# A change to a kernel

A Trainium2 kernel in raw Bass. Each change is traced through the code before it is run; then its result is given, and at the end why.

## The inputs

From the reference program:

~~~python
kernel_name = 'mk_xattn_ffn_d2_seqx_r8_1f17cd'
~~~

The reference program's inputs, by name, type and shape:

~~~text
x: float32 [8, 128, 512]
ctx_4096: float32 [8, 128, 512]
mask_1x1xSxS2_ff0: float32 [1, 1, 128, 128]
L0_xattn_Wq: float32 [512, 512]
L0_xattn_bq: float32 [512]
L0_xattn_Wk: float32 [512, 512]
L0_xattn_bk: float32 [512]
L0_ffn_W: float32 [512, 512]
L0_ffn_b: float32 [512]
L0_ffn_A: float32 [64, 512]
L0_ffn_B: float32 [512, 64]
L0_ffn_gate_w: float32 [4, 512]
L0_ffn_gate_b: float32 [4]
L1_xattn_q_proj_w: float32 [4096, 512]
L1_xattn_k_proj_w: float32 [1024, 512]
L1_xattn_v_proj_w: float32 [1024, 512]
L1_xattn_o_proj_w: float32 [512, 4096]
L1_xattn_q_norm_w: float32 [128]
L1_xattn_k_norm_w: float32 [128]
L1_ffn_gate_w: int32 [512, 1792]
L1_ffn_gate_z: int32 [4, 1792]
L1_ffn_gate_s: float32 [4, 1792]
L1_ffn_up_w: int32 [512, 1792]
L1_ffn_up_z: int32 [4, 1792]
L1_ffn_up_s: float32 [4, 1792]
L1_ffn_down_w: int32 [1792, 512]
L1_ffn_down_z: int32 [14, 512]
L1_ffn_down_s: float32 [14, 512]
~~~

## The kernel

This version passes the check below. Parts that the changes do not touch are left out, as marked.

~~~python
from contextlib import ExitStack
import concourse.bass as bass
from concourse import mybir
F32 = mybir.dt.float32
F32R = mybir.dt.float32r
I32 = mybir.dt.int32
ALU = mybir.AluOpType
ACT = mybir.ActivationFunctionType
AX_X = mybir.AxisListType.X
P = 128
T = 8
HALF = T // 2
D = 512
KT = D // P
TOK = T * P
NKV = 8
REP = 4
RANKS = (8, 16, 32, 64)
# ... lines 19 to 27 left out
WQ0, WKEY, WFFN, WVAL = 12, 16, 24, 28
WGRP = 36
# ... lines 30 to 33 left out
STEPS = NKV * T
DONE = T + STEPS
BODY = 2 * T
def cross_attention_ffn(nc, x, ctx, ctxT, wk0, wq0, bqk, wkey, wffn, wval, agT, bTb, gate_b, norm_w, mask,
                        wqo, ffn_w, ffn_z, ffn_s, out):
    with ExitStack() as stack:
        def sb(name, shape, dt=F32):
            return stack.enter_context(nc.sbuf_tensor(name, shape, dt))
        def sem(name):
            return stack.enter_context(nc.semaphore(name))
        resid = sb("resid", [P, T, D])
        xnT_hi = sb("xnT_hi", [P, KT, TOK], F32R)
        xnT_lo = sb("xnT_lo", [P, KT, TOK], F32R)
        split = sb("split", [P, 4, 2 * KT * D], F32R)
        kv = sb("kv", [P, 2 * T * KT * 2 * P])
        raw = sb("raw", [P, 2, D])
        tb = sb("tb", [P, 2 * D])
        land = sb("land", [P, 2, 2 * D])
        headT = sb("headT", [P, D])
# ... lines 53 to 59 left out
        ident = sb("ident", [P, P])
        mask_sb = sb("mask_sb", [P, P])
        mhalf = sb("mhalf", [P, T])
        eps = sb("eps", [P, T])
        eps_sum = sb("eps_sum", [P, REP])
        bias = sb("bias", [P, 2 * KT])
        nw = sb("nw", [P, 2])
        wqk = sb("wqk", [P, 1])
# ... lines 68 to 75 left out
        ssq = sb("ssq", [P, 2, REP])
        msq = sb("msq", [P, 2, REP])
        rms = sb("rms", [P, 4, REP])
        nmax = sb("nmax", [P, T])
        rsum = sb("rsum", [P, T])
        rinv = sb("rinv", [P, T])
        sc = sb("sc", [P, T, NR])
# ... lines 83 to 88 stand in the diff
            return raw[:, i, :] if i < 2 else land[:, 1, (i - 2) * D:(i - 1) * D]
        QUART = KT * TOK
        q0T = kv[:, 0:QUART].rearrange("p (m n) -> p m n", m=KT)
        k0T = kv[:, QUART:2 * QUART].rearrange("p (m n) -> p m n", m=KT)
        ctxn = kv[:, 2 * QUART:3 * QUART].rearrange("p (b n) -> p b n", b=T)
        xnT32 = kv[:, 3 * QUART:4 * QUART].rearrange("p (m n) -> p m n", m=KT)
        o = 2 * QUART
        hs = kv[:, o:o + T * RMAX].rearrange("p (b n) -> p b n", b=T)
        hmT = kv[0:RMAX + 1, o + T * RMAX:o + T * RMAX + TOK]
# ... lines 98 to 104 stand in the diff
        def unit_raw(par, which):
            a = (2 * par + which) * UW
            return kv[:, a:a + UW]
        def gated(par):
            a = 4 * UW + par * TOK
            return kv[:, a:a + TOK]
        accT = kv[:, 2 * QUART:3 * QUART].rearrange("p (c n) -> p c n", c=KT)
        upped, tmp_a, tmp_b, tmp_c = (kv[:, 3 * QUART + k * TOK:3 * QUART + (k + 1) * TOK] for k in range(4))
        hidden = tb[:]
        def unit_w(par, part):
            return split[:, 1 - par, part * D:(part + 1) * D]
        def unit_h(par, part):
            a = (2 * par + part) * TOK
            return split[:, 2:4, :].rearrange("p b n -> p (b n)")[:, a:a + TOK]
        def wbuf(b, part):
            return split[:, b, part * KT * D:(part + 1) * KT * D].rearrange("p (m n) -> p m n", m=KT)
        def ctxT_half(h, part):
            return wbuf(2 + h, part)
# ... lines 123 to 129 stand in the diff
                k, h = c // 3, c % 3 - 1
                if h < 0:
                    return wbuf(0, part)[:, k, :]
                return ctxT_half(h, part)[:, k, :]
            if c < WKEY:
                return wbuf(1, part)[:, c - WQ0, :]
            if c < WFFN:
                return wbuf((c - WKEY) // KT, part)[:, c % KT, :]
            if c < WVAL:
                return wbuf(0, part)[:, c - WFFN, :]
            if c < WGRP:
                return wbuf(1 - (c - WVAL) // KT, part)[:, c % KT, :]
            g, k = divmod(c - WGRP, 2 * KT)
            return wbuf((WQ_BUF if k < KT else WO_BUF)[g % 2], part)[:, k % KT, :]
        def chunk_raw(c):
            if c < FIRST:
                return kv[:, 3 * QUART + c * D:3 * QUART + (c + 1) * D]
            return raw_slot(c % RING)
        p0T = (headT, prob)
        def as32(ap):
            return ap.bitcast(F32)
        def heads(ap):
            return ap.rearrange("p (h n) -> p h n", h=REP)
        def over(col, n):
            return col.unsqueeze(2).to_broadcast([P, col.shape[1], n])
        def tile(t):
            return slice(t * P, (t + 1) * P)
# ... lines 157 to 166 stand in the diff
            return land[:, c % 2, :].rearrange("p (b s h a) -> p b s h a", b=KT, s=2, h=REP)[:, :, which]
        def by_head(ap):
            return ap.rearrange("p (h b a) -> p b h a", h=REP, b=KT)
        pair = [stack.enter_context(nc.psum_tensor(f"pair{i}", [P, 2 * D], F32)) for i in range(4)]
        bank = [pair[i // 2][:, i % 2 * D:(i % 2 + 1) * D] for i in range(8)]
# ... lines 172 to 178 left out
        s_wqk = sem("wqk_ready")
# ... lines 180 to 192 left out
        s_xlo = sem("ln_lo")
# ... lines 194 to 201 left out
        s_pe0 = sem("probs0_copied")
        s_pv0 = sem("pv0")
        s_at0 = sem("attended0")
        s_ka = sem("key_product")
        s_ks = sem("key_squares")
# ... lines 207 to 214 stand in the diff
        s_one = sem("ones_row")
        s_he = sem("lora_copied")
        s_w = sem("ffn0_product")
        s_add = sem("resid_added")
# ... lines 219 to 226 left out
        s_qt = sem("q_copied")
        s_bw = sem("blocks_written")
        s_br = sem("blocks_landed")
        s_c = sem("scores")
# ... lines 231 to 268 left out
        def lo_done(eng, c):
            if isinstance(c, int) and c < WQ0 and c % 3:
                eng.wait_ge(s_loc, c - c // 3)
            elif isinstance(c, int) and c < WQ0:
                eng.wait_ge(s_lo, c // 3 + 1)
            elif isinstance(c, int) and c < WGRP + KT:
                eng.wait_ge(s_lo, c - WQ0 + KT + 1)
            elif isinstance(c, int) and c == WGRP + POOL_EARLY:
                eng.wait_ge(s_lo, WGRP + KT - WQ0 + KT + 1)
            elif isinstance(c, int) and c < WGRP + LATE:
                eng.wait_ge(s_elo, c - WGRP - KT + 1 - (c > WGRP + POOL_EARLY))
            else:
                eng.wait_ge(s_lo, c - WQ0 + KT + 1 - (LATE - KT - 1))
        def at(p, k):
            return k if p is None else BODY * p + k
# ... lines 284 to 293 left out
        LAST = UNITS - 1
# ... lines 295 to 320 left out
        def _(sp):
            def load(c, src):
                if c >= FIRST + RING:
                    lo_done(sp, c - RING)
                sp.dma_start(chunk_raw(c), src).then_inc(s_first[c] if c < FIRST else s_raw[c % RING], 16)
            for k in range(KT):
                load(3 * k, wk0[k])
                for h in range(2):
                    load(3 * k + 1 + h, ctxT[k, :, h * D:(h + 1) * D])
                if k in (1, 2):
                    half = slice(HALF * (k - 1), HALF * k)
                    sp.dma_start(resid[:, half, :], x[half].rearrange("b p d -> p b d")).then_inc(s_x[k - 1], 16)
# ... lines 333 to 348 stand in the diff
                lo_done(sp, WGRP + n - (2 if n >= KT + 2 else KT))
                sp.dma_start(raw[:, n % 2, :], wqo[n]).then_inc(s_wq[n % 2], 16)
            def bounce_columns(c):
                return slice(0 if c < STEPS else P, 2 * P if c >= PLAG else P)
            def bounce_write(c):
                cols = bounce_columns(c)
                if c < STEPS:
                    sp.wait_ge(s_tq, c + 1)
                if c >= PLAG:
                    sp.wait_ge(s_tp, c - PLAG + 1)
                if c >= 2:
                    sp.wait_ge(s_br, 16 * (c - 1))
                for quad in range(KT):
                    rows = slice(32 * quad, 32 * (quad + 1))
                    sp.dma_start(scr[c % 2][:, :, quad, cols].rearrange("d e c -> e d c"),
                                 tb[rows, :].rearrange("e (d c) -> e d c", d=KT)[:, :, cols]).then_inc(s_bw, 16)
            def bounce_read(c):
                cols = bounce_columns(c)
                sp.wait_ge(s_bw, 16 * KT * (c + 1))
                if c >= 2:
                    sp.wait_ge(s_qt, min(c - 1, STEPS))
                if c >= PLAG + 2:
                    sp.wait_ge(s_ptl, c - PLAG - 1)
                sp.dma_start(land[:, c % 2, :].rearrange("p (b c) -> p b c", b=KT)[:, :, cols],
                             scr[c % 2].rearrange("d e b c -> (d e) b c")[:, :, cols]).then_inc(s_br, 16)
# ... lines 374 to 387 left out
            def load_part(i, par, which):
                src = (ffn_w[i], ffn_z[bass.ds(i, 1), :].to_broadcast([P, UW]))[which]
                sp.dma_start(unit_raw(par, which).bitcast(I32), src).then_inc(s_uw[par], 16)
            for j in range(-LEAD, STEPS - 2):
                step(j)
                if j in FIRST_UNITS:
                    par, which = FIRST_UNITS[j]
                    sp.wait_ge(s_c, T * -(-(par + 1) * 2 * UW // TOK))
                    load_part(par, par, which)
            with sp.Fori(0, UNITS // 2 - 1) as p:
                for u in range(2):
                    sp.wait_ge(s_uu, 2 * p + u + 1)
                    sp.wait_ge(s_ud, 2 * p + u + 1)
                    for which in range(2):
                        load_part(2 * p + u + 2, u, which)
            for t in range(T):
                by_pool = sum(k <= t for k in OUT_POOL)
                if t in OUT_POOL:
                    sp.wait_ge(s_po, by_pool)
                else:
                    sp.wait_ge(s_add, DONE + t + 1 - by_pool)
                sp.dma_start(out[t], resid[:, t, :]).then_inc(s_out, 16)
            sp.wait_ge(s_out, 16 * T)
        @block.gpsimd
        def _(pool):
            pool.memset(ident[:], 0.0).then_inc(s_const, 1)
            pool.memset(mhalf[:], -0.5).then_inc(s_const, 1)
# ... lines 415 to 417 left out
            pool.affine_select(out=ident[:], in_=ident[:], compare_op=ALU.not_equal, fill=1.0, base=0,
# ... lines 419 to 424 left out
            def ln_rstd(k, h):
                n = 2 * k + h
                first, end = LN_GROUPS[h] if k == 3 else (HALF * h, HALF * (h + 1))
                cols, size = slice(first, end), end - first
                pool.wait_ge(s_ag, T * k + end)
                pool.tensor_tensor(veps[:, cols], mv[:, cols, 1], eps[:, 0:size], ALU.add).then_inc(s_ve, 1)
                pool.wait_ge(s_ve, n + 1)
                pool.tensor_tensor(rstd[:, cols], veps[:, cols], mhalf[:, 0:size], ALU.pow).then_inc(s_rstd, 1)
            def rms_of(par, n, s_in, s_mid, s_done):
                pool.wait_ge(s_in, n)
                pool.tensor_tensor(msq[:, par, :], ssq[:, par, :], eps[:, 0:REP], ALU.add).then_inc(s_mid, 1)
                pool.wait_ge(s_mid, n)
                pool.tensor_tensor(rms[:, par, :], msq[:, par, :], mhalf[:, 0:REP], ALU.pow).then_inc(s_done, 1)
            for k in range(2):
                lo(3 * k)
            ln_rstd(0, 0)
            lo(3 * 2)
            lo(3 * 3)
            ln_rstd(0, 1)
            for c in range(WQ0, WFFN):
                lo(c)
            for m in range(2 * T):
                rms_of(m % 2, m + 1, s_ks, s_km, s_kr)
                if m in (1, 3):
                    ln_rstd(1, m // 2)
                if T + 1 <= m < T + 1 + KT:
                    lo(WFFN + m - (T + 1))
            for c in range(WVAL, WVAL + 2 * KT):
# ... lines 453 to 455 left out
            for c in range(WGRP, WGRP + KT):
                lo(c)
            def sub(i, p, cols, done):
                n, par = unit_at(p, i), i % 2
                turn = n // 2 if p is None else p + i // 2
                zero = unit_raw(par, 1)[:, cols].bitcast(I32)
                pool.wait_ge(s_uw[par], 32 * (turn + 1))
                pool.tensor_tensor(zero, unit_raw(par, 0)[:, cols].bitcast(I32), zero, ALU.subtract).then_inc(done, 1)
# ... lines 464 to 469 left out
            def hidden_lo(i, p):
                n, par = unit_at(p, i), i % 2
                pool.wait_ge(s_hh, n + 1)
                pool.tensor_tensor(unit_h(par, 1), hidden, as32(unit_h(par, 0)), ALU.subtract).then_inc(s_hl, 1)
# ... lines 474 to 493 left out
            def weight_lo(n, p):
                pool.wait_ge(s_wh, at(p, n) - KT + 1)
                pool.tensor_tensor(chunk_dst(WGRP + n, 1), raw[:, n % 2, :], as32(chunk_dst(WGRP + n, 0)),
                                   ALU.subtract).then_inc(s_lo, 1)
            def step(j, p):
# ... lines 499 to 505 left out
                if valid(j + LEAD - 1):
# ... lines 507 to 509 left out
                    pool.tensor_tensor(msq[:, i % 2, :], ssq[:, i % 2, :], eps_sum[:], ALU.add).then_inc(s_ms, 1)
# ... lines 511 to 513 left out
                    pool.tensor_tensor(rms[:, i % 4, :], msq[:, i % 2, :], mhalf[:, 0:REP], ALU.pow).then_inc(s_rr, 1)
# ... lines 515 to 577 left out
        def _(act):
            def hi(c):
# ... lines 580 to 584 left out
                act.activation(chunk_dst(c, 0), chunk_raw(c), ACT.Copy).then_inc(s_hi, 1)
            def ln_hi(k, t, keep=False):
# ... lines 587 to 589 left out
                if keep:
                    act.activation(xnT32[:, :, tile(t)], src, ACT.Copy)
                act.activation(xnT_hi[:, :, tile(t)], src, ACT.Copy).then_inc(s_xhi, 1)
            for c in range(WQ0):
# ... lines 594 to 596 left out
            hi(WQ0)
            act.wait_ge(s_small, 80)
            for n in range(4 * KT):
# ... lines 600 to 607 left out
                if 1 <= n < KT:
                    hi(WQ0 + n)
                if 2 * KT <= n < 3 * KT:
                    hi(WKEY + n - 2 * KT)
            for c in range(WKEY + KT, WFFN):
                hi(c)
            p0 = norm[:].rearrange("p a n -> p (a n)")
            for b in range(T):
                act.wait_ge(s_nm0, b // HALF + 1)
                act.activation(p0[:, tile(b)], bank[4 + b // HALF][:, tile(b % HALF)], ACT.Exp,
                               bias=nmax[:, b:b + 1], scale=SCALE0, accum_out=rsum[:, b:b + 1]).then_inc(s_ex0, 1)
            for h in range(2):
                act.wait_ge(s_pt0, HALF * (h + 1))
                act.activation(p0T[h][:], bank[h][:], ACT.Copy).then_inc(s_pe0, 1)
            def squares(src, par, s_done):
                for h in range(REP):
# ... lines 624 to 646 stand in the diff
                if c == WVAL:
                    act.wait_ge(s_ka, 2 * T)
                hi(c)
            for h in range(2):
                act.wait_ge(s_ht, HALF * (h + 1))
                act.activation(hmT[0:RMAX, h * D:(h + 1) * D], bank[4 + h][0:RMAX, :], ACT.Copy).then_inc(s_he, 1)
            act.wait_ge(s_w, T)
            for c in range(WVAL + KT, WGRP):
                hi(c)
            def copy_values(m):
                act.wait_ge(s_v, m + 1)
                vb, t = divmod(m, T)
                act.activation(val[:, t * NKV * P + vb * D:t * NKV * P + (vb + 1) * D], bank[6 + m % 2][:],
                               ACT.Copy).then_inc(s_ve1, 1)
            for m in range(T + 3):
# ... lines 662 to 664 left out
                for c in ((WGRP, WGRP + 1, WGRP + 2), (WGRP + 3,))[m - T + 1] if T - 1 <= m <= T else ():
                    hi(c)
            def weight_hi(n, p):
                turn = (n - KT) // 2 + 1 if p is None else BODY // 2 * p + (n - KT) // 2 + 1
# ... lines 669 to 676 left out
                act.activation(chunk_dst(WGRP + n, 0), raw[:, n % 2, :], ACT.Copy).then_inc(s_wh, 1)
            def step(j, p):
                def valid(k):
                    return 0 <= k and (p is not None or k < STEPS)
                if valid(j):
# ... lines 682 to 684 left out
                    act.activation(aoT_hi[:], bank[6][:], ACT.Copy).then_inc(s_ah, 1)
                if valid(j + LEAD - 1):
# ... lines 687 to 692 left out
                    for h in range(REP):
# ... lines 694 to 700 left out
                if p is not None or 0 <= j < STEPS - 10:
                    weight_hi(10 + j, p)
                if valid(j + LEAD - 1):
                    i = j + LEAD - 1
# ... lines 705 to 711 stand in the diff
                    if i >= 1 or p is not None:
                        act.wait_ge(s_e, at(p, i))
                    act.activation(vcur_hi[:], val[:, bass.ds(g * P + (i % T) * NKV * P, P)], ACT.Copy)\
                        .then_inc(s_vh, 1)
# ... lines 716 to 718 left out
                if valid(j + 2):
# ... lines 720 to 723 left out
                    act.activation(by_head(probT_hi[:]), landed(i + PLAG, 1), ACT.Copy).then_inc(s_pt, 1)
                if valid(j + 4):
# ... lines 726 to 729 left out
                    for h in range(REP):
# ... lines 731 to 733 left out
            def ready(i, p, cols, part, done):
                act.activation(unit_w(i % 2, part), unit_raw(i % 2, 1)[:, cols].bitcast(I32), ACT.Copy).then_inc(done, 1)
# ... lines 736 to 754 left out
            with act.Fori(0, STEPS // BODY - 1) as p:
                for j in range(WARM, WARM + BODY):
                    step(j, p)
            for j in range(STEPS - BODY + WARM, STEPS):
# ... lines 759 to 779 left out
            def first(h, which):
# ... lines 781 to 783 left out
                for k in range(2):
                    act.wait_ge(s_it, 2 * KT * h + KT * which + k + 1)
                    act.activation((dst, tmp)[k][:, half(h)], bank[src[k]][:], ACT.Copy,
                                   scale=gu_s[:, 0, KT * which + k:KT * which + k + 1]).then_inc(s_ta, 1)
            def silu(i, p, cols=slice(0, TOK)):
                act.activation(gated(i % 2)[:, cols], gated(i % 2)[:, cols], ACT.Silu).then_inc(s_si, 1)
            def take(i, p, pos, dst, scale):
                act.wait_ge(s_it, item(unit_at(p, i), pos))
                act.activation(dst, pair[pos % 4][:], ACT.Copy, scale=scale).then_inc(s_ta, 1)
            def hidden_hi(i, p):
                n, par = unit_at(p, i), i % 2
                act.wait_ge(s_hm, n + 2)
                act.activation(unit_h(par, 0), hidden, ACT.Copy).then_inc(s_hh, 1)
            def unit(i, p):
                n, par = unit_at(p, i), i % 2
# ... lines 799 to 851 left out
            def last_hi(h):
                act.wait_ge(s_hm, UNITS + 1 + h)
                act.activation(unit_h(LAST % 2, 0)[:, half(h)], hidden[:, half(h)], ACT.Copy).then_inc(s_hh, 1)
# ... lines 855 to 859 left out
            act.activation(tmp_b, pair[13 % 4][:], ACT.Copy, scale=down_s[:, 1 - LAST % 2, 3:4]).then_inc(s_ta, 1)
            act.wait_ge(s_ds, UNITS)
            for e, (h, c) in enumerate(((0, 0), (0, 3), (1, 0))):
# ... lines 863 to 865 left out
                act.activation((tmp_a if c == 0 else tmp_c)[:, half(h)], bank[last_bank(c, h)][:], ACT.Copy,
                               scale=down_s[:, LAST % 2, c:c + 1]).then_inc(s_ta, 1)
            for e, t in enumerate(OUT_POOL):
                act.wait_ge(s_ot, t + 1)
                act.activation(out_tmp(e), bank[out_bank(t)][:], ACT.Copy).then_inc(s_oc, 1)
        @block.vector
        def _(dve):
            def ln_tile_stats(t):
                dve.bn_stats(st[:, t, :], resid[:, t, :]).then_inc(s_st, 1)
            def ln_stats(k, h, first=None, end=None, done=0):
                first, end = HALF * h if first is None else first, HALF * (h + 1) if end is None else end
                for t in range(first + done, end):
                    ln_tile_stats(t)
                ln_aggr(k, first, end)
            def ln_aggr(k, first, end):
                for t in range(first, end):
                    dve.wait_ge(s_st, T * k + t + 1)
                    dve.bn_aggr(mv[:, t, :], st[:, t, :]).then_inc(s_ag, 1)
            def ln_norm(k, t):
                n = T * k + t
                group = [h for h, (first, _) in enumerate(LN_GROUPS) if t >= first][-1] if k == 3 else t // HALF
# ... lines 887 to 889 left out
                dve.tensor_scalar(ln_buf(k, t), resid[:, t, :], mv[:, t, 0:1], rstd[:, t:t + 1],
                                  ALU.subtract, ALU.mult).then_inc(s_xn, 1)
            def ln_lo(k, t):
                n = T * k + t
                dve.wait_ge(s_xhi, n + 1)
                dve.tensor_tensor(xnT_lo[:, :, tile(t)], ln_bank(k, t)[:].rearrange("p (m n) -> p m n", m=KT),
                                  as32(xnT_hi[:, :, tile(t)]), ALU.subtract).then_inc(s_xlo, 1)
# ... lines 897 to 910 left out
            dve.tensor_tensor(wqk[:], nw[:, 0:1], nw[:, 1:2], ALU.mult).then_inc(s_wqk, 1)
# ... lines 912 to 915 left out
            for h in range(2):
                cols = slice(HALF * h, HALF * (h + 1))
                dve.wait_ge(s_sc0, HALF * (h + 1))
                dve.tensor_reduce(rinv[:, cols], heads(bank[4 + h][:]), AX_X, ALU.max).then_inc(s_mx0, 1)
                dve.wait_ge(s_mx0, h + 1)
                dve.tensor_scalar(nmax[:, cols], rinv[:, cols], -SCALE0, None, ALU.mult).then_inc(s_nm0, 1)
            dve.wait_ge(s_nm0, 2)
            for h in range(2):
                cols = slice(HALF * h, HALF * (h + 1))
                dve.wait_ge(s_ex0, HALF * (h + 1))
# ... lines 926 to 940 stand in the diff
                                         in1=resid[:, b, :], op0=ALU.mult, op1=ALU.add).then_inc(s_at0, 1)
            for m in range(2, 2 * T + 1):
# ... lines 943 to 952 stand in the diff
                if m == 4:
                    ln_stats(1, 1, done=2)
                if m == 6:
                    dve.memset(hmT[RMAX:RMAX + 1, :], 1.0).then_inc(s_one, 1)
                if 5 <= m < 5 + T:
                    ln_lo(1, m - 5)
            for h in range(2):
                cols = slice(HALF * h, HALF * (h + 1))
                src = bank[6 + h][:, 0:HALF * (RMAX + NR)].rearrange("p (b n) -> p b n", b=HALF)
                dve.wait_ge(s_h, HALF * (h + 1))
                dve.tensor_copy(hs[:, cols, :], src[:, :, 0:RMAX])
                dve.tensor_tensor(sc[:, cols, :], src[:, :, RMAX:RMAX + NR],
# ... lines 965 to 974 left out
            for r in range(1, NR):
                rows = slice(RANKS[r - 1], RANKS[r])
                dve.tensor_tensor(hs[:, :, rows], hs[:, :, rows],
                                  ind[:, :, r - 1:r].to_broadcast([P, T, RANKS[r] - RANKS[r - 1]]), ALU.mult)\
# ... lines 979 to 993 left out
            def early_lo(n):
                dve.wait_ge(s_wh, n - KT + 1)
                dve.tensor_tensor(chunk_dst(WGRP + n, 1), raw[:, n % 2, :], as32(chunk_dst(WGRP + n, 0)),
                                  ALU.subtract).then_inc(s_elo, 1)
            def step(j, p):
                def valid(k):
                    return 0 <= k and (p is not None or k < STEPS)
                if valid(j + 3):
# ... lines 1002 to 1004 left out
                    dve.reciprocal(rinv[:, 0:REP], rsum[:, 0:REP]).then_inc(s_ri, 1)
# ... lines 1006 to 1010 left out
                if valid(j + 3):
# ... lines 1012 to 1014 left out
                    dve.transpose(blocks_of(1), split32(prob[:])).then_inc(s_tp, 1)
                if valid(j + LEAD):
# ... lines 1017 to 1020 left out
                    dve.transpose(blocks_of(0), split32(bank[i % 2][:])).then_inc(s_tq, 1)
                if valid(j + 4):
                    i = j + 4
                    n = at(p, i)
                    dve.wait_ge(s_c, n + 1)
                    dve.wait_ge(s_rr, n + 1)
                    for h in range(REP):
                        cur = bank[2 + i % 2][:, tile(h)]
# ... lines 1029 to 1064 left out
            def take(i, p, pos, dst, scale, acc, in_place=False):
                cur = pair[pos % 4][:]
# ... lines 1067 to 1070 left out
            def take_down(i, p, pos, c, first):
                n = unit_at(p, i)
                owner = n - (1 if pos > 4 else 2)
                scale = down_s[:, (i - (1 if pos > 4 else 2)) % 2, c:c + 1]
                dve.wait_ge(s_ds, owner + 1)
                if first:
                    dve.wait_ge(s_it, item(n, pos))
                    dve.tensor_scalar(accT[:, c, :], pair[pos % 4][:], scale, None, ALU.mult).then_inc(s_tv, 1)
                else:
                    take(i, p, pos, accT[:, c, :], scale, accT[:, c, :])
            def times_silu(i, cols, src, done):
                dve.tensor_tensor(hidden[:, cols], src, gated(i % 2)[:, cols], ALU.mult).then_inc(s_hm, 1)
            def unit(i, p):
                n, par = unit_at(p, i), i % 2
                g = gated(par)
                def scale(k):
# ... lines 1087 to 1111 left out
            def first_take(h, k, src, dst, in_place=False):
                which = 0 if dst is not upped else 1
                dve.wait_ge(s_it, 2 * KT * h + KT * which + k + 1)
                cur = bank[src][:]
# ... lines 1116 to 1129 left out
            g0 = gated(0)
# ... lines 1131 to 1150 left out
            def last_sum(h):
                cur = bank[2 * (10 % 4) + h][:]
# ... lines 1153 to 1155 left out
                dve.scalar_tensor_tensor(out=cur, in0=cur, scalar=gu_s[:, LAST % 2, 2 * KT - 1:2 * KT],
                                         in1=upped[:, half(h)], op0=ALU.mult, op1=ALU.add).then_inc(s_u3, 1)
# ... lines 1158 to 1170 left out
            dve.scalar_tensor_tensor(out=accT[:, 2, :], in0=pair[12 % 4][:], scalar=down_s[:, 1 - LAST % 2, 2:3],
                                     in1=accT[:, 2, :], op0=ALU.mult, op1=ALU.add).then_inc(s_tv, 1)
            dve.wait_ge(s_ds, UNITS)
            for h, c in ((0, 1), (0, 2), (1, 3), (1, 1), (1, 2)):
# ... lines 1175 to 1179 left out
                dve.scalar_tensor_tensor(out=dst, in0=bank[last_bank(c, h)][:], scalar=down_s[:, LAST % 2, c:c + 1],
                                         in1=dst, op0=ALU.mult, op1=ALU.add).then_inc(s_tv, 1)
# ... lines 1182 to 1187 left out
        def _(pe):
            def three(dst, l_hi, l_lo, r_hi, r_lo, first, last):
                pe.matmul(dst, l_hi, r_hi, start=first, stop=False)
                pe.matmul(dst, l_hi, r_lo, start=False, stop=False)
                return pe.matmul(dst, l_lo, r_hi, start=False, stop=last)
            def ln_transpose(k, t):
# ... lines 1194 to 1199 left out
                elif k == 3 and t >= HALF:
                    pe.wait_ge(s_xlo, n - 3)
                elif n >= 2 and not (k == 3 and t < HALF):
                    pe.wait_ge(s_xlo, n - 1)
                for m in range(KT):
                    done = pe.transpose(ln_bank(k, t)[:, tile(m)], ln_buf(k, t)[:, tile(m)], ident[:])
                done.then_inc(s_xt, 1)
            pe.wait_ge(s_const, 5)
            def kq0(n, k):
# ... lines 1209 to 1212 left out
                done = three(bank[KQ_BANK[n % 6]][:], wbuf(is_q, 0)[:, k, tile(m)], wbuf(is_q, 1)[:, k, tile(m)],
# ... lines 1214 to 1216 left out
            for k in range(KT):
                lo_done(pe, 3 * k)
                lo_done(pe, 3 * k + 1)
                for n in (0, 2, 4, 1, 3, 5) if k == 0 else range(6):
                    if n == 1:
                        lo_done(pe, 3 * k + 2)
# ... lines 1223 to 1227 left out
            for n in range(6, 4 * KT):
                if n == 2 * KT:
                    lo_done(pe, WKEY - 1)
                    pe.wait_ge(s_xlo, T)
# ... lines 1232 to 1238 left out
                    done = pe.matmul(bank[4 + b // HALF][:, tile(b % HALF)], q0T[:, m, tile(b)], k0T[:, m, tile(b)],
                                     start=(m == 0), stop=(m == KT - 1))
                done.then_inc(s_sc0, 1)
            def keys(m):
# ... lines 1243 to 1252 stand in the diff
            p0 = norm[:].rearrange("p a n -> p (a n)")
            for b in range(T):
                pe.wait_ge(s_ex0, b + 1)
                pe.transpose(bank[b // HALF][:, tile(b % HALF)], p0[:, tile(b)], ident[:]).then_inc(s_pt0, 1)
            keys(1)
# ... lines 1258 to 1263 stand in the diff
                          start=True, stop=True).then_inc(s_pv0, 1)
            def dense(t):
# ... lines 1266 to 1291 stand in the diff
                    c = (t % HALF) * (RMAX + NR)
                    done = pe.matmul(bank[6 + t // HALF][:, c:c + RMAX + NR], xnT32[:, k, tile(t)], ag_sb[:, k, :],
                                     start=(k == 0), stop=(k == KT - 1))
# ... lines 1295 to 1301 stand in the diff
            for t in range(T):
                pe.transpose(bank[4 + t // HALF][0:RMAX, tile(t % HALF)], hs[:, t, :], ident[:]).then_inc(s_ht, 1)
            pe.wait_ge(s_he, 1)
            pe.wait_ge(s_one, 1)
# ... lines 1306 to 1308 left out
            for t in range(HALF, T):
                pe.wait_ge(s_add, t - HALF + 1)
                dense(t)
                routed(t)
            def values(m):
                vb, t = divmod(m, T)
                if t == 0:
                    lo_done(pe, WVAL + KT * (vb + 1) - 1)
                if m >= 2:
                    pe.wait_ge(s_ve1, m - 1)
                for k in range(KT):
                    done = three(bank[6 + m % 2][:], ctxT_tile(t, 0, k), ctxT_tile(t, 1, k),
# ... lines 1321 to 1330 left out
            def first(h, which, k, b):
                product(bank[b][:], unit_w(0, which)[:, tile(k)], xnT_hi[:, k, half(h)], xnT_lo[:, k, half(h)])\
                    .then_inc(s_it, 1)
            def both(i, p, q, kind, k):
                par = i % 2
                for h in range(2):
                    if kind in "GU":
                        w, r_hi, r_lo = unit_w(par, 0 if kind == "G" else 1), xnT_hi[:, k, half(h)], xnT_lo[:, k, half(h)]
                    else:
                        w, r_hi, r_lo = unit_w(par, 2), unit_h(par, 0)[:, half(h)], unit_h(par, 1)[:, half(h)]
# ... lines 1341 to 1349 left out
            def unit(i, p):
                n = unit_at(p, i)
                for pos, (kind, k) in enumerate(ORDER):
# ... lines 1353 to 1375 left out
                    if kind == "D" and k == 0:
                        pe.wait_ge(s_ud, n)
                        pe.wait_ge(s_hl, n)
                    both(i - {"G": 0, "U": 0, "D": 1, "E": 2}[kind], p, pos % 4, kind, k)
            def step(j, p):
# ... lines 1381 to 1384 left out
                if valid(j + LEAD):
                    i = j + LEAD
                    n, t = at(p, i), i % T
                    if t == 0:
                        lo_done(pe, WGRP + n + KT - 1)
                    if i == T and p is None:
                        lo_done(pe, WGRP + LATE - 1)
                    if i < T and p is None:
                        pe.wait_ge(s_xlo, 2 * T + t + 1)
# ... lines 1394 to 1397 left out
                    for k in range(KT):
                        done = three(bank[i % 2][:], xnT_hi[:, k, tile(t)], xnT_lo[:, k, tile(t)],
                                     wbuf(b, 0)[:, k, :], wbuf(b, 1)[:, k, :], k == 0, k == KT - 1)
                    done.then_inc(s_a, 1)
                for m in VALUES_AT.get(j, ()) if p is None and j < -2 else ():
                    values(m)
# ... lines 1404 to 1416 stand in the diff
                    n = at(p, i)
                    if i == 0 and p is None:
                        pe.wait_ge(s_ve1, 2 * T - 1)
                    pe.wait_ge(s_ptl, n + 1)
# ... lines 1421 to 1423 left out
                    three(bank[6][:], vcur_hi[:], vcur_lo[:], probT_hi[:], probT_lo[:], True, True)\
# ... lines 1425 to 1430 left out
                if valid(j):
                    n, t = at(p, j), j % T
                    if t == 0:
                        lo_done(pe, WGRP + n + 2 * KT - 1)
# ... lines 1435 to 1439 left out
                    for h in range(REP):
                        done = three(bank[7][:], aoT_hi[:, tile(h)], aoT_lo[:, tile(h)],
                                     wbuf(b, 0)[:, h, :], wbuf(b, 1)[:, h, :], h == 0, h == REP - 1)
# ... lines 1443 to 1446 left out
                if p is None and j == STEPS - 2:
                    pe.wait_ge(s_ex, STEPS)
                    pe.wait_ge(s_ug, 1)
                    pe.wait_ge(s_xlo, 3 * T + HALF)
                    for k in range(KT):
                        first(0, 0, k, k)
            for j in range(-LEAD, WARM):
                step(j, None)
            with pe.Fori(0, STEPS // BODY - 1) as p:
                for j in range(WARM, WARM + BODY):
                    step(j, p)
            for j in range(STEPS - BODY + WARM, STEPS):
# ... lines 1459 to 1462 left out
            first(0, 1, 0, 6)
            ln_transpose(3, T - 2)
            for k in range(1, 3):
                pe.wait_ge(s_xlo, 3 * T + HALF + k)
                first(0, 1, k, 3 + k)
            ln_transpose(3, T - 1)
            pe.wait_ge(s_ta, 3)
            first(0, 1, 3, 6)
            pe.wait_ge(s_xlo, 4 * T)
            for k, b in enumerate((1, 2, 3, 7)):
# ... lines 1473 to 1476 left out
                first(1, 0, k, b)
            for k, b in enumerate((0, 4, 5, 6)):
# ... lines 1479 to 1484 left out
                first(1, 1, k, b)
# ... lines 1486 to 1510 left out
            for t in range(T):
# ... lines 1512 to 1516 left out
                for c in range(KT):
                    done = pe.transpose(bank[out_bank(t)][:, tile(c)], accT[:, c, tile(t)], ident[:])
                done.then_inc(s_ot, 1)
def _program(nc, shapes):
    args = {n: nc.dram_tensor(f"in_{n}_dram", s, d, kind="ExternalInput").ap() for n, s, d in shapes}
    args["out"] = nc.dram_tensor("out_0_dram", (T, P, D), F32, kind="ExternalOutput").ap()
    cross_attention_ffn(nc, **args)
def kernel(**inputs):
# ... lines 1525 to 1528 left out
    def rows(w):
        return w.T
    def blocks(w, n):
        return w.reshape(-1, P, w.shape[1] // n, n).transpose(2, 0, 1, 3)
    def units(w):
        return w.reshape(KT, P, UNITS, P).transpose(2, 1, 0, 3).reshape(UNITS, P, D)
    def unit_rows(w):
        return w.reshape(KT, UNITS, P).transpose(1, 0, 2).reshape(UNITS, D)
    laid = {
        "x": a["x"],
        "ctx": a["ctx_4096"],
        "ctxT": a["ctx_4096"].reshape(TOK, D).T.reshape(KT, P, TOK),
# ... lines 1541 to 1547 stand in the diff
            .reshape(KT, P, RMAX + NR).transpose(1, 0, 2),
        "bTb": np.concatenate([rows(a["L0_ffn_B"]), a["L0_ffn_b"][None]], 0),
        "gate_b": a["L0_ffn_gate_b"][None],
        "norm_w": np.stack([a["L1_xattn_q_norm_w"], a["L1_xattn_k_norm_w"]], 1),
        "mask": a["mask_1x1xSxS2_ff0"][0, 0],
        "wqo": np.concatenate([blocks(rows(a["L1_xattn_q_proj_w"]), D),
                               rows(a["L1_xattn_o_proj_w"]).reshape(NKV, REP, P, D)], 1).reshape(-1, P, D),
        "ffn_w": np.concatenate([units(a["L1_ffn_gate_w"]), units(a["L1_ffn_up_w"]),
                                 a["L1_ffn_down_w"].reshape(UNITS, P, D)], 2),
        "ffn_z": np.concatenate([unit_rows(a["L1_ffn_gate_z"]), unit_rows(a["L1_ffn_up_z"]),
                                 a["L1_ffn_down_z"]], 1),
        "ffn_s": np.concatenate([a["L1_ffn_gate_s"].reshape(KT, UNITS, P).transpose(2, 1, 0),
                                 a["L1_ffn_up_s"].reshape(KT, UNITS, P).transpose(2, 1, 0),
                                 a["L1_ffn_down_s"].reshape(UNITS, KT, P).transpose(2, 0, 1)], 2),
# ... lines 1562 to 1567 left out
~~~

## The check

Each version is built for the chip and then run in the instruction-level simulator with its race detector on. The run must end, and the outputs must be finite and agree with the reference within bounds. A version can fail by a data race, a semaphore race, a deadlock, NaN or inf, wrong values, a read of memory that it has not written, or a refusal by the build. The simulator fills memory that was never written with NaN and refuses most reads of bytes that still belong to an earlier tile.

## Change 1, to the kernel above

~~~diff
--- before.py
+++ after.py
@@ -83,6 +83,7 @@
         pmax = sb("pmax", [P, T, NR])
         ind = sb("ind", [P, T, NR - 1])
         scr = nc.dram_tensor("block_bounce", (2, KT, 32, KT, 2 * P), F32, kind="Internal").ap()
+        key_scr = nc.dram_tensor("key_bounce", (4, KT, 32, KT, P), F32, kind="Internal").ap()
         norm = tb[:].rearrange("p (a n) -> p a n", a=2)
         score, sq = land[:, 0, 0:D], land[:, 0, D:2 * D]
         def raw_slot(i):
@@ -98,7 +99,13 @@
         o += T * RMAX + TOK
         btb_sb = kv[0:RMAX + 1, o:o + D]
         ag_sb = kv[:, o + D:o + D + KT * (RMAX + NR)].rearrange("p (m n) -> p m n", m=KT)
-        keyT = kv[:, 0:2 * QUART]
+        def key_tile(m):
+            return kv[:, m * D:(m + 1) * D]
+        def key_columns(g, t):
+            u, h = g % 2, g // 2
+            return key_tile(u * T + t).rearrange("p (b c) -> p b c", b=KT)[:, :, h * 32:(h + 1) * 32]
+        def key_columns_at(p, u, h, t):
+            return key_tile(u * T + t).rearrange("p (b c) -> p b c", b=KT)[:, :, bass.ds(p * 32 + h * 32, 32)]
         val = kv[:, 2 * QUART:4 * QUART]
         UW = 3 * D
         GATE, UP, DOWN = (slice(k * D, (k + 1) * D) for k in range(3))
@@ -123,7 +130,8 @@
         def ctxT_tile(t, part, k):
             return ctxT_half(t // HALF, part)[:, k, (t % HALF) * P:(t % HALF + 1) * P]
         KQ_BANK = (0, 1, 2, 3, 6, 7)
-        PV_BANK = (2, 3, 4, 5)
+        PV_BANK = (2, 3, 0, 1)
+        KEY_BANK = (6, 7, 4, 5)
         WQ_BUF, WO_BUF = (1, 0), (2, 3)
         def chunk_dst(c, part):
             if c < WQ0:
@@ -157,10 +165,14 @@
         def ln_buf(k, t):
             return kv[:, 2 * QUART + t * D:2 * QUART + (t + 1) * D] if k == 3 else (headT, score)[t % 2][:]
         def ln_bank(k, t):
-            return bank[(4, 5, 0, 1, 4, 5, 7, 0)[t] if k == 3 else 4 + t % 2]
+            return bank[(4, 5, 0, 1, 4, 5, 7, 0)[t] if k == 3 else (2 if k == 1 else 4) + t % 2]
         LN_GROUPS = ((0, HALF), (HALF, HALF + 2), (HALF + 2, T - 1), (T - 1, T))
         def split32(ap):
             return ap.rearrange("p (h d e) -> p d h e", h=REP, d=KT)
+        def turned(m):
+            return tb[:, m % 2 * D:(m % 2 + 1) * D]
+        def by_block(ap):
+            return ap.rearrange("p (d h a) -> p d h a", d=KT, h=REP)
         def blocks_of(which):
             return tb[:].rearrange("p (d s h a) -> p d s h a", d=KT, s=2, h=REP)[:, :, which]
         def landed(c, which):
@@ -207,8 +219,9 @@
         s_km = sem("key_meansq")
         s_kr = sem("key_rms")
         s_kn = sem("key_normed")
-        s_kt = sem("key_transposed")
-        s_ke = sem("key_copied")
+        s_kt = sem("key_blocks_turned")
+        s_kw = [sem("key_blocks_written0"), sem("key_blocks_written1")]
+        s_kl = [sem("key_landed0"), sem("key_landed1")]
         s_h = sem("lora_down_product")
         s_rt = sem("routing_chain")
         s_ht = sem("lora_transposed")
@@ -333,16 +346,41 @@
             for dst, src in ((bias, bqk), (nw, norm_w), (mask_sb, mask), (gb, gate_b.to_broadcast([P, NR])),
                              (gds, ffn_s)):
                 sp.dma_start(dst[:], src).then_inc(s_small, 16)
-            for c in range(WQ0, WGRP):
-                w, c0 = [(w, c0) for w, c0 in ((wq0, WQ0), (wkey, WKEY), (wffn, WFFN), (wval, WVAL))
-                         if c >= c0][-1]
-                load(c, w[c - c0])
+            def weights(first, end):
+                for c in range(first, end):
+                    w, c0 = [(w, c0) for w, c0 in ((wq0, WQ0), (wkey, WKEY), (wffn, WFFN), (wval, WVAL))
+                             if c >= c0][-1]
+                    load(c, w[c - c0])
+            for c in range(WQ0, WFFN + KT):
+                weights(c, c + 1)
                 if c == WKEY - 1:
                     sp.dma_start(ctxn, ctx.rearrange("b p d -> p b d")).then_inc(s_ctxn, 16)
                 if c == WFFN - 1:
                     sp.wait_ge(s_pv0, T)
                     sp.dma_start(ag_sb, agT).then_inc(s_lora, 16)
                     sp.dma_start(btb_sb, bTb).then_inc(s_lora, 16)
+            def key_write(m):
+                sp.wait_ge(s_kt, m + 1)
+                if m >= 4:
+                    sp.wait_ge(s_kl[m % 2], 16 * (m // 2 - 1))
+                for quad in range(KT):
+                    sp.dma_start(key_scr[m % 4][:, :, quad, :].rearrange("d e c -> e d c"),
+                                 turned(m)[32 * quad:32 * (quad + 1), :].rearrange("e (d c) -> e d c", d=KT))\
+                        .then_inc(s_kw[m % 2], 16)
+            def key_read(m):
+                sp.wait_ge(s_kw[m % 2], 16 * KT * (m // 2 + 1))
+                sp.dma_start(key_tile(m), key_scr[m % 4].rearrange("d e b c -> (d e) (b c)"))\
+                    .then_inc(s_kl[m % 2], 16)
+            key_write(0)
+            key_write(1)
+            key_read(0)
+            for m in range(3, 2 * T + 2):
+                if m <= 2 * T:
+                    key_write(m - 1)
+                key_read(m - 2)
+                if T + 4 <= m < T + 4 + KT:
+                    weights(WVAL + m - T - 4, WVAL + m - T - 3)
+            weights(WVAL + KT, WGRP)
             for k in range(KT):
                 load(WGRP + k, wqo[k])
             def group_chunk(n):
@@ -624,23 +662,15 @@
                     done = act.activation(sq[:, tile(h)], src[:, tile(h)], ACT.Square, scale=float(P) ** -0.5,
                                           accum_out=ssq[:, par, h:h + 1])
                 done.then_inc(s_done, 1)
-            act.wait_ge(s_wqk, 1)
-            for m in range(2 * T + 2):
-                if m < 2 * T:
-                    act.wait_ge(s_ka, m + 1)
-                    if m >= 2:
-                        act.wait_ge(s_kr, m - 1)
-                    if m >= 1:
-                        act.wait_ge(s_ks, m)
-                    squares(bank[6 + m % 2], m % 2, s_ks)
+            for m in range(2 * T):
+                act.wait_ge(s_ka, m + 1)
+                if m >= 2:
+                    act.wait_ge(s_kr, m - 1)
+                if m >= 1:
+                    act.wait_ge(s_ks, m)
+                squares(bank[KEY_BANK[m % 4]], m % 2, s_ks)
                 if 5 <= m < 5 + T:
                     ln_hi(1, m - 5, keep=True)
-                if m >= 2:
-                    n = m - 2
-                    act.wait_ge(s_kt, n + 1)
-                    g0 = REP * (n // T)
-                    act.activation(keyT.rearrange("p (g n) -> p g n", g=NKV)[:, g0:g0 + REP, tile(n % T)],
-                                   heads(bank[2 + n % 2][:]), ACT.Copy, scale=wqk[:, 0:1]).then_inc(s_ke, 1)
                 if T + 1 <= m < T + 1 + KT:
                     hi(WFFN + m - (T + 1))
             for c in range(WVAL, WVAL + KT):
@@ -705,7 +735,9 @@
                     act.wait_ge(s_br, 16 * (at(p, i) + 1))
                     if p is not None or i >= 1:
                         act.wait_ge(s_c, at(p, i))
-                    act.activation(by_head(headT[:]), landed(i, 0), ACT.Copy).then_inc(s_qt, 1)
+                    if i == 0 and p is None:
+                        act.wait_ge(s_wqk, 1)
+                    act.activation(by_head(headT[:]), landed(i, 0), ACT.Copy, scale=wqk[:, 0:1]).then_inc(s_qt, 1)
                 if valid(j + 2):
                     i = j + 2
                     g = i // T if p is None else 2 * p + i // T
@@ -926,15 +958,20 @@
                 dve.reciprocal(rinv[:, cols], rsum[:, cols]).then_inc(s_ri0, 1)
             def key_norm(n):
                 dve.wait_ge(s_kr, n + 1)
+                cur = heads(bank[KEY_BANK[n % 4]][:])
+                dve.tensor_tensor(cur, cur, over(rms[:, n % 2, :], P), ALU.mult).then_inc(s_kn, 1)
+            def key_turn(n):
+                dve.wait_ge(s_kn, n + 1)
                 if n == 0:
                     dve.wait_ge(s_pt0, T)
                 if n >= 2:
-                    dve.wait_ge(s_kt, n - 1)
-                dve.tensor_tensor(heads(norm[:, n % 2, :]), heads(bank[6 + n % 2][:]), over(rms[:, n % 2, :], P),
-                                  ALU.mult).then_inc(s_kn, 1)
+                    dve.wait_ge(s_kw[n % 2], 16 * KT * (n // 2))
+                dve.transpose(by_block(turned(n)), split32(bank[KEY_BANK[n % 4]][:])).then_inc(s_kt, 1)
             for b in range(T):
                 if b % HALF == 0:
                     key_norm(b // HALF)
+                if b % HALF == 2:
+                    key_turn(b // HALF)
                 dve.wait_ge(s_ri0, b // HALF + 1)
                 dve.wait_ge(s_pv0, b + 1)
                 dve.scalar_tensor_tensor(out=resid[:, b, :], in0=bank[PV_BANK[b % 4]][:], scalar=rinv[:, b:b + 1],
@@ -943,10 +980,12 @@
                 if m == 2:
                     dve.wait_ge(s_at0, T)
                     ln_stats(1, 0)
+                if m >= 3:
+                    key_norm(m - 1)
                 if 3 <= m < 3 + T:
                     ln_norm(1, m - 3)
                 if m >= 3:
-                    key_norm(m - 1)
+                    key_turn(m - 1)
                 if m == 3:
                     ln_tile_stats(HALF)
                     ln_tile_stats(HALF + 1)
@@ -1243,10 +1282,10 @@
                 kb, t = divmod(m, T)
                 if t == 0:
                     lo_done(pe, WKEY + KT * (kb + 1) - 1)
-                if m >= 2:
-                    pe.wait_ge(s_kn, m - 1)
+                if m >= len(KEY_BANK):
+                    pe.wait_ge(s_kt, m - len(KEY_BANK) + 1)
                 for k in range(KT):
-                    done = three(bank[6 + m % 2][:], ctxT_tile(t, 0, k), ctxT_tile(t, 1, k),
+                    done = three(bank[KEY_BANK[m % 4]][:], ctxT_tile(t, 0, k), ctxT_tile(t, 1, k),
                                  wbuf(kb, 0)[:, k, :], wbuf(kb, 1)[:, k, :], k == 0, k == KT - 1)
                 done.then_inc(s_ka, 1)
             keys(0)
@@ -1258,6 +1297,8 @@
             pe.wait_ge(s_ctxn, 16)
             for b in range(T):
                 pe.wait_ge(s_pe0, b // HALF + 1)
+                if b == 3:
+                    pe.wait_ge(s_pe0, 2)
                 if b >= 4:
                     pe.wait_ge(s_at0, b - 3)
                 pe.matmul(bank[PV_BANK[b % 4]][:], p0T[b // HALF][:, tile(b % HALF)], ctxn[:, b, :],
@@ -1266,26 +1307,17 @@
                 for k in range(KT):
                     three(bank[t % 4][:], xnT_hi[:, k, tile(t)], xnT_lo[:, k, tile(t)],
                           wbuf(0, 0)[:, k, :], wbuf(0, 1)[:, k, :], k == 0, False)
-            for m in range(2, 2 * T + 2):
-                if m < 2 * T:
-                    keys(m)
-                else:
-                    if m == 2 * T:
-                        lo_done(pe, WVAL - 1)
-                    dense(m - 2 * T)
+            for m in range(2, 2 * T):
+                keys(m)
                 if 4 <= m < 4 + T:
                     ln_transpose(1, m - 4)
-                if m >= 2:
-                    n = m - 2
-                    if n == 0:
-                        pe.wait_ge(s_at0, T)
-                    pe.wait_ge(s_kn, n + 1)
-                    if n >= 2:
-                        pe.wait_ge(s_ke, n - 1)
-                    for h in range(REP):
-                        done = pe.transpose(bank[2 + n % 2][:, tile(h)], norm[:, n % 2, tile(h)], ident[:])
-                    done.then_inc(s_kt, 1)
+            lo_done(pe, WVAL - 1)
+            pe.wait_ge(s_at0, T)
+            for t in range(2):
+                pe.wait_ge(s_xlo, T + t + 1)
+                dense(t)
             pe.wait_ge(s_lora, 32)
+            pe.wait_ge(s_kt, 2 * T)
             pe.wait_ge(s_xlo, 2 * T)
             for t in range(T):
                 for k in range(KT):
@@ -1295,7 +1327,6 @@
                 done.then_inc(s_h, 1)
             def routed(t):
                 pe.matmul(bank[t % 4][:], hmT[:, tile(t)], btb_sb, start=False, stop=True).then_inc(s_w, 1)
-            pe.wait_ge(s_ke, 2 * T)
             for t in range(2, HALF):
                 dense(t)
             pe.wait_ge(s_rt, 3 + NR + NR - 1)
@@ -1404,13 +1435,16 @@
                 if valid(j + 4):
                     i = j + 4
                     n, t = at(p, i), i % T
-                    g = i // T if p is None else 2 * p + i // T
+                    if i == 0 and p is None:
+                        for par in range(2):
+                            pe.wait_ge(s_kl[par], 16 * T)
+                    g = i // T
+                    cols = key_columns(g, t) if p is None else key_columns_at(p, g % 2, g // 2, t)
                     pe.wait_ge(s_qt, n + 1)
                     if p is not None or i >= 2:
                         pe.wait_ge(s_ex, n - 1)
                     for h in range(REP):
-                        done = pe.matmul(bank[2 + i % 2][:, tile(h)], headT[:, tile(h)],
-                                         keyT[:, bass.ds(g * TOK + t * P, P)], start=True, stop=True)
+                        done = pe.matmul(bank[2 + i % 2][:, tile(h)], headT[:, tile(h)], cols, start=True, stop=True)
                     done.then_inc(s_c, 1)
                 def attend():
                     i = j + 1
@@ -1541,7 +1575,8 @@
         "wk0": rows(a["L0_xattn_Wk"]).reshape(KT, P, D),
         "wq0": rows(a["L0_xattn_Wq"]).reshape(KT, P, D),
         "bqk": np.concatenate([a["L0_xattn_bq"].reshape(KT, P).T, a["L0_xattn_bk"].reshape(KT, P).T], 1),
-        "wkey": blocks(rows(a["L1_xattn_k_proj_w"]), D).reshape(2 * KT, P, D),
+        "wkey": blocks(rows(a["L1_xattn_k_proj_w"]).reshape(D, REP, 2, P).transpose(0, 2, 1, 3).reshape(D, 2 * D), D)
+            .reshape(2 * KT, P, D),
         "wffn": rows(a["L0_ffn_W"]).reshape(KT, P, D),
         "wval": blocks(rows(a["L1_xattn_v_proj_w"]), D).reshape(2 * KT, P, D),
         "agT": rows(np.concatenate([a["L0_ffn_A"], a["L0_ffn_gate_w"]], 0))
~~~

### Trace

1. Hunks in order.
 - `key_scr`: internal DRAM, four slots of (KT,32,KT,P).
 - `keyT` becomes `key_tile(m)` (kv columns m*512), `key_columns` and `key_columns_at`.
 - `PV_BANK` becomes (2,3,0,1); `KEY_BANK` is (6,7,4,5).
 - `ln_bank` for k==1 moves to banks 2 and 3; `turned` and `by_block` view tb.
 - Semaphores: `s_ke` goes, `s_kt` changes meaning, `s_kw[2]` and `s_kl[2]` arrive.
 - SP: weight loads reordered, with `key_write`/`key_read` added.
 - ACT: key copy removed, wqk scale moved to the headT copy.
 - DVE: key_norm in place in PSUM, key_turn into tb.
 - PE: keys use four banks, transposes removed, dense waits changed, the score operand changed.
 - Host: wkey columns permuted.

2. Key layout. `split32` views the bank as (h,d,e) with column h*128+d*32+e, reordered "p d h e". `by_block` gives tb column d*128+h*32+a. The DVE transposes 32×32 blocks, so input partition 32q+a, block (d,h), element e lands at partition 32q+e, column d*128+h*32+a. `key_write` sends rows of quad q to `key_scr[slot][d,e,q,c]`, c=h*32+a. `key_read` gives partition d*32+e, column q*128+h*32+a. So the partition is the head feature and the token is 32q+a. `key_columns` takes `[:, :, h*32:(h+1)*32]`, giving (q,a): 128 tokens in order. This closes.

3. Group mapping. The host permutation reshapes columns to (REP,2,P) and transposes to (2,REP,P): half u, slot h holds original group 2h+u. `key_columns(g,t)` uses u=g%2, h=g//2, so group g. Tile index u*T+t matches m=kb*T+t with kb=u. In the loop `g = i // T`, and the former g was 2p+i//T. With i//T=2 at WARM overlap, 2p+2 gives u=0, h=p+1; `key_columns_at(p, 0, 1, t)` is `bass.ds(p*32+32, 32)`. Good. The range has p up to STEPS//BODY-2 = 2; h*32 with h=1 gives at most 96, within 128. The matmul moving operand is [128,4,32], step 128 elements: partition from dim 0, legal. Slicing an AP by a dynamic `bass.ds` occurs elsewhere on plain columns; here it is on the last dim of a rearranged 3-D AP, as a DynSlice on an inner dim. The use `val[:, bass.ds(...)]` is likewise a dynamic slice of a free dim, on plain columns. Its output is [P,128] against rhs [128,4,32]: free counts agree.

4. Overlap of `key_tile` in kv. Tiles 0..15 cover columns 0..8191, which is 2*QUART with QUART=4096. These were q0T and k0T, read by the scores matmuls (s_sc0). Does `key_read(0)` follow those reads? It waits `s_kw[0] >= 64`, which follows s_kt ≥ 1, which follows `dve.wait_ge(s_pt0, T)` at n=0. pt0 transposes follow the score matmuls on the PE and its Exps. Ordered.

5. tb use. `norm = tb`, and p0 = norm is 1024 columns. `key_turn(0)` writes tb after s_pt0=T, so the p0 reads are complete. `turned(m)` reuse: n≥2 waits `s_kw[n%2] >= 64*(n//2)`, meaning writes n-2 done. For n=2: 64; write 0 only can give s_kw[0]=64, since write 2 needs s_kt ≥ 3, itself after this wait. Sound. `key_write` m≥4 waits `s_kl[m%2] >= 16*(m//2-1)`: m=4 needs 16, read 0 done; slot m%4 is free. Read 2 may already be in flight on the same semaphore: could read 2's increments meet 16? SP order: m=3: key_write(2), key_read(1); m=4: key_write(3), key_read(2); m=5: key_write(4) waits s_kl[0] ≥ 16 while reads 0 and 2 are both issued. Partial increments of two DMAs in flight can mix, so what decides the wait of 16 is whether read 0 has landed before read 2 is issued. The Trainium skill's DMA page warns of exactly this: two DMAs in flight sharing one semaphore.

6. Is anything else ordering read 0 before read 2? `key_read(2)` waits s_kw[0] ≥ 128, write 2 finished. write 2 waits s_kt ≥ 3; key_turn(2) waits s_kw[0] ≥ 64, write 0 only. On `s_kl`, SP waits on read 0 first at key_write(4). Between key_read(0) and key_read(2) on SP there is no wait on s_kl. So at the wait, no `s_kl` wait has yet ordered read 2 after read 0: a value of 16 on s_kl[0] might be met by different increments, unless the wait for write 2, issued after read 0 on the same queue, implies read 0. The older code spaces with `bounce_write`: c≥2 waits `s_br >= 16*(c-1)`; at c=2 this needs 16. There its sequence matters: is read 1 issued before write 2? The `step` lines are left out, so this comparison is undecided. If reads there trail writes, one semaphore would count two reads only if read c-1 precedes write c.ACT's `wait_ge(s_br, 16*(at(p,i)+1))` likewise shows no printed order between two reads, so this point stays possible, not certain.

7. Removed waits. `keys(m)` formerly waited `s_kn >= m-1`, tying the product of key m to the normalization of key m-2. Now it waits `s_kt >= m-3`, i.e. key_turn(m-4). PSUM is safe with four banks. What else rested on the old wait? `rms[:, par, :]` still has par = m%2, written by `rms_of` on gpsimd after `s_in` (s_ks) and s_km only. `key_norm(n)` reads `rms[:, n % 2, :]`. Does anything hold rms_of(n+2) until key_norm(n) has read? No printed wait on s_kn remains except `key_turn`.

8. Early trips by hand.
 - rms_of(2), rms_of(3): gpsimd runs `ln_rstd(1, 0)` after m=1, which waits `s_ag >= T+4`; the DVE gives that in its m=2 trip, after key_norm(0) and key_norm(1). Ordered.
 - rms_of(4), rms_of(5): `ln_rstd(1, 1)` after m=3 waits s_ag ≥ T+8, given in the DVE's m=4 trip after key_norm(3). Ordered.
 - rms_of(6) writes rms[:,0,:] against key_norm(4), the DVE's m=5 trip. gpsimd waits s_ks ≥ 7. squares(6) waits s_ka 7, s_kr 5, s_ks 6, and follows ln_hi(1,0), which depends on ln_transpose(1,0). keys(6) waits s_kt ≥ 3 (DVE m=3) and follows ln_transpose(1,1), fed by ln_norm(1,1) in DVE m=4; its s_xlo wait is n-1=8, the earlier layer. All of these precede key_norm(4). `s_kr >= 5` says rms_of(4) finished, not that it was read. No chain is left.

9. Later trips: rms_of(8) against key_norm(6): keys(8) follows ln_transpose(1,3), n=11, waiting s_xlo 10, ln_lo(1,1) in DVE m=6, whereas key_norm(6) is m=7. ln_norm(1,3), also awaited, is m=6. Unordered again. At m≥12 no layer norm ties remain at all, and keys(15) needs only key_turn(11) while key_norm(13) reads rms[1].

10. Other places. `p0T` in banks 0 and 1 is copied before PV writes them (s_pe0 ≥ 1 at b=2, ≥ 2 at b=3). Layer-norm banks 2 and 3 are free after s_at0=T. `tb` reuse in the step loop follows the last key writes, since SP issues `weights(WVAL + KT, WGRP)` after key_read(15), and the values need those chunks. The wqk wait precedes the first headT copy. In-place key_norm has one PSUM tensor input. No cycle appears between SP, DVE and PE: key_write(4) needs read 0 only.

11. Weighing: the layout, groups and banks hold. The lost s_kn tie leaves gpsimd's write of rms[n%2] unordered with the DVE's read two keys earlier, on printed lines, from rms_of(6) on. The shared s_kl count is a weaker second suspicion, of a semaphore race. The forecast is a data race on `rms`.

Verdict before the run: it fails with a data race (chance of passing: 10 in 100).

### Result

The version failed with a data race.

~~~text
RaceCondition: Single-core race (core 0)
WRITE(rms) without proper synchronization with prior op READ(rms) which is DVE instruction #82, but this WRITE is only synchronized with DVE instructions through #81.
Prior Instruction I-3968 : DVE TensorTensor wait:S[key_rms]>=5 out=[dt.float32@pair3_set:[[1024, 128], [1, 512]]] in=[dt.float32@pair3_set:[[1024, 128], [1, 512]], dt.float32@rms_set:[[16, 128], [1, 4], [0, 128]]] op=AluOpType.mult  update:S[key_normed]++1
[cut]
~~~

## Trying a fix

Step 8 holds: `S[key_rms]>=5`, DVE #82 is `key_norm(4)`; the unsynchronized write is `rms_of(6)`. The pool loop must count `s_kn` to m-1. Steps 5 and 6 stay a doubt, which the message does not show; as a precaution `key_write(m)` is to count all m//2 issued same-parity reads. The message is cut.

~~~diff
--- before.py
+++ after.py
@@ -363,5 +363,5 @@
                 sp.wait_ge(s_kt, m + 1)
                 if m >= 4:
-                    sp.wait_ge(s_kl[m % 2], 16 * (m // 2 - 1))
+                    sp.wait_ge(s_kl[m % 2], 16 * (m // 2))
                 for quad in range(KT):
                     sp.dma_start(key_scr[m % 4][:, :, quad, :].rearrange("d e c -> e d c"),
@@ -483,4 +483,6 @@
                 lo(c)
             for m in range(2 * T):
+                if m >= 2:
+                    pool.wait_ge(s_kn, m - 1)
                 rms_of(m % 2, m + 1, s_ks, s_km, s_kr)
                 if m in (1, 3):
~~~

The pool's wait puts each `rms` write after the read two keys earlier; `key_norm(m-2)` needs only `rms_of(m-2)`, so no cycle forms. `key_write(m)` now waits for reads through m-2, already issued, and the next same-parity read follows that wait. No semaphore is added. The remaining risk is a later fault which the first stop hid, perhaps in the score operand or in a reuse of `tb` resting on left-out lines. Chance of passing: 80 in 100.

The patched version failed with a data race.

~~~text
RaceCondition: Single-core race (core 0)
WRITE(kv) without proper synchronization with prior op READ(kv) which is PE instruction #1901, but this WRITE is only synchronized with PE instructions through #1897. The current op is SDMA packets on HWDGE queue of SP (qSPDynamicHW) engines 0,1,2,3,4,5,6,7,8,9,10,11,12,13,14,15 (#352 on engine 0).
Prior Instruction I-7229 :  PE Matmult out=[dt.float32@pair1_set+384:[[1024, 128], [1, 128]]] in=[dt.float32@kv_set:R[PE_tmp_7224][[16384, 128], [128, 4], [1, 32]], dt.float32@headT_set+384:[[512, 128], [1, 128]]] start_tensor_calc=True stop_tensor_calc=True tile_size=(128, 128) tile_position=(0, 0)  update:S[scores]++1
[cut]
~~~

### A second try, on top of the first

The `rms` race is gone; a fault it hid shows. PE #1901 is a score matmul reading key columns of `kv`; SP's write is synchronized only through #1897. It is likely `load_part` of the first units; the message is cut. The wait `T * -(-(par + 1) * 2 * UW // TOK)` gives 24 and 48, right when group g held columns from g*TOK. `key_tile` now keeps four groups in each 512 columns. Unit 0 covers tiles 0 to 5, last read by group 6 at t=5, score 54; unit 1 covers tiles 6 to 11, last read by group 7 at t=3, score 60. The keys of `FIRST_UNITS` are left out, and a bigger count there could block SP before the bounces those scores need. So the loads must also move, to steps 50 and 56.

~~~diff
--- before.py
+++ after.py
@@ -429,8 +429,10 @@
             for j in range(-LEAD, STEPS - 2):
                 step(j)
-                if j in FIRST_UNITS:
-                    par, which = FIRST_UNITS[j]
-                    sp.wait_ge(s_c, T * -(-(par + 1) * 2 * UW // TOK))
-                    load_part(par, par, which)
+                for par in range(2):
+                    scored = STEPS - 2 * T + (par + 1) * 2 * UW // D
+                    if j == scored - 4:
+                        sp.wait_ge(s_c, scored)
+                        for which in range(2):
+                            load_part(par, par, which)
             with sp.Fori(0, UNITS // 2 - 1) as p:
                 for u in range(2):
~~~

Counts 54 and 60 follow the last reads of tiles 5 and 11, so both loads are ordered after every score reading their bytes. `s_uw` still receives 32 for each unit. The columns of `gated` are likely written only after all scores. The new risk is a deadlock: the left-out bounce order may not supply those scores by steps 50 and 56, or the pool may want unit 1 in an earlier step. That keeps the chance moderate. Chance of passing: 66 in 100.

The patched version passed the check.

The passing run confirms the wait on `s_kn` and counts 54 and 60 with the moved loads; the patched version was not run on a chip. The patch cures both faults shown. The `s_kl` hunk was not tested alone: `key_write(m)` now waits for the read of key m-2, though its slot held m-4, which gives up an overlap. Steps 50 and 56 rested on a guess at left-out `FIRST_UNITS` and bounce lines.

## Why change 1 failed

Rule (the code, and the Trainium skill's architecture page, which says that engines synchronize only through semaphores): a Pool overwrite of `rms` must be ordered after the DVE read of that slot. In the passing kernel `keys(m)` waited `s_kn` at `m - 1`, so `key_norm(m-2)` preceded product m and, through `s_ka` and `s_ks`, the overwrite.

The second fault has the same form. SP may load a unit over `kv` only after the last score that reads any byte of it. Before the change each group had its own columns and the scores finish group by group, so a count taken from the columns named the last reader. Once a tile holds several groups, the count has to follow the last of them.

A chip would be exposed to the first fault too: Pool could change the scale under a late DVE read and give wrong keys (not run).

The trace in hindsight. The forecast was right for the first failure, by the right cause; steps 7 and 8 decided it. The second fault was missed: step 4 checks the new `key_tile` columns against their earlier users, but not against the unit loads that follow.

Step 9 is false in "At m≥12 no layer norm ties remain at all": `keys(12)` is queued after `ln_transpose(1, 7)`, whose `s_xlo` wait is 14 and reaches DVE trip m=10. That still does not cover `key_norm(10)` in trip m=11, so the finding stands.

Step 8's tie through `ln_norm(1,1)` and step 6's bounce comparison rest on left-out lines.

Step 11 leaves the `s_kl` doubt open. The increments of read 2 are not ordered after the wait for 16 at `key_write(4)`, but SP issues read 2 only behind the full count of write 2, which was issued after read 0 on the same queue and engines, so the increments of read 0 land first. No run reported it, and the patched version counts both reads.

To carry over. When a wait is loosened because one buffer gained slots (here PSUM banks from two to four), list every other buffer the old wait also guarded and check that its slot count matches the new distance or that another wait orders each overwrite after the last read, as the wait on `s_kn` does here. When a layout changes, recount also each later wait whose number was worked out from the old columns.
